# A change to a kernel

A Trainium2 kernel in Tile for eight cores. Each change is traced through the code before it is run; then its result is given, and at the end why.

## The inputs

From the reference program:

~~~python
kernel_name = 'mk_decoder_postln_d1_seqx_r8_0bf160'
~~~

The reference program's inputs, by name, type and shape, before any split over the cores:

~~~text
x: bfloat16 [8, 128, 512]
ctx_4096: bfloat16 [8, 128, 512]
mask_1x1xSxS2_ff0: bfloat16 [1, 1, 128, 128]
L0_xattn_q_proj_w: bfloat16 [4096, 512]
L0_xattn_k_proj_w: bfloat16 [1024, 512]
L0_xattn_v_proj_w: bfloat16 [1024, 512]
L0_xattn_o_proj_w: bfloat16 [512, 4096]
L0_xattn_q_norm_w: bfloat16 [128]
L0_xattn_k_norm_w: bfloat16 [128]
L0_ffn_gate_w: bfloat16 [513, 3]
L0_ffn_gate_b: bfloat16 [3]
L0_ffn_w1: bfloat16 [3, 512, 512]
L0_ffn_b1: bfloat16 [3, 512]
L0_ffn_w2: bfloat16 [3, 512, 512]
L0_ffn_b2: bfloat16 [3, 512]
~~~

## The kernel

This version passes the check below.

~~~python
import numpy as np
import ml_dtypes
import concourse.bass as bass
from concourse import mybir
from concourse.kernels.custom_comms.mesh import (
    tile_mesh_allgather_device,
    tile_mesh_alltoall_device,
)
AX = ("core_a", "core_b", "hbm")
GROUPS = [list(range(8))]
ACT = mybir.ActivationFunctionType
ALU = mybir.AluOpType
X = mybir.AxisListType.X
BF = mybir.dt.bfloat16
F32 = mybir.dt.float32
def input_shard_spec():
    return {
        "x": (None, None, AX),
        "ctx_4096": (AX, None, None),
        "L0_xattn_q_proj_w": (AX, None),
        "L0_xattn_k_proj_w": (AX, None),
        "L0_xattn_v_proj_w": (AX, None),
        "L0_xattn_o_proj_w": (None, AX),
    }
def _constants():
    i = np.arange(128)
    eye = np.eye(128)
    block = np.where((i[:, None] % 16) == (i[None, :] % 16), 0.0, -1e30)
    cb = np.concatenate([eye, 2 * eye, block], axis=1).astype(ml_dtypes.bfloat16)
    ones = np.ones((128, 128))
    row0 = np.zeros((128, 128))
    row0[0] = 1
    vis = int(128 * 0.3)
    tv = np.zeros((128, 2))
    tv[vis:, 0] = 1.0 / ((128 - vis) * 512)
    tv[:vis, 1] = 1.0 / (vis * 512)
    cf = np.concatenate([ones, row0, tv], axis=1).astype(np.float32)
    return cb, cf
def kernel(tc, ins, outs):
    nc = tc.nc
    cb_np, cf_np = _constants()
    cb_dram = nc.inline_tensor(cb_np, name="consts_bf16")
    cf_dram = nc.inline_tensor(cf_np, name="consts_f32")
    x, ctx = ins["x"], ins["ctx_4096"]
    out = outs[0]
    with (
        tc.sbuf_pool(name="once", bufs=1) as pool,
        tc.sbuf_pool(name="work", bufs=3) as work,
        tc.psum_pool(name="ps", bufs=1) as ps,
        tc.manual_schedule(
            engines={
                mybir.EngineType.PE, mybir.EngineType.Activation, mybir.EngineType.DVE, mybir.EngineType.SP,
            }
        ),
    ):
        def after(inst, point):
            tc.add_manual_dep(
                inst.ins, point.ins.name,
                mybir.DependencyInfo(mybir.DependencyClass.Sync, mybir.DependencyReason.DATA),
                reason="spread the loads",
            )
        def pst(name, tag):
            bufs = {"q": 2, "s": 2, "o": 1, "x": 1, "m": 1}[tag]
            return ps.tile([128, 512], F32, name=name, tag=tag, bufs=bufs)
        tbank = ps.tile([128, 2, 512], BF, name="tbank")
        turn = [0]
        def bft(name, tag):
            if tag == "t":
                turn[0] ^= 1
                return tbank[:, turn[0], :]
            bufs = {"q": 2, "s": 2, "o": 1, "x": 1, "m": 1}[tag]
            return ps.tile([128, 1024], BF, name=name, tag=tag, bufs=bufs)
        chain = [None]
        def pl(inst):
            if chain[0] is not None:
                tc.add_manual_dep(
                    inst.ins, chain[0].name,
                    mybir.DependencyInfo(mybir.DependencyClass.NoSync, mybir.DependencyReason.DATA),
                    reason="Pool order",
                )
            chain[0] = inst.ins
            return inst
        def send(kind, dst, src, stream):
            def go():
                if kind == "gather":
                    tile_mesh_allgather_device(
                        tc, dst, src, "R p f -> S p R f", replica_groups=GROUPS, stream=stream
                    )
                else:
                    tile_mesh_alltoall_device(tc, dst, src, replica_groups=GROUPS, stream=stream)
            if chain[0] is None:
                go()
            else:
                with tc.issue_after(chain[0]):
                    go()
            for ins in reversed(nc.cur_bb.bb.instructions):
                if isinstance(ins, mybir.InstRemoteDMABroadcastHostgenTriggerAnt):
                    chain[0] = ins
                    break
        cb = pool.tile([128, 384], BF, name="cb")
        xs = pool.tile([128, 8, 64], BF, name="xs")
        cx = pool.tile([128, 512], BF, name="cx")
        wk = pool.tile([128, 512], BF, name="wk")
        wv = pool.tile([128, 512], BF, name="wv")
        wq = pool.tile([128, 4, 512], BF, name="wq")
        wo = pool.tile([128, 4, 512], BF, name="wo")
        cf = pool.tile([128, 258], F32, name="cf")
        msk = pool.tile([128, 128], BF, name="msk")
        w1 = pool.tile([128, 3, 4, 512], BF, name="w1")
        w2 = pool.tile([128, 3, 4, 512], BF, name="w2")
        nw = pool.tile([128, 2], BF, name="nw")
        b1 = pool.tile([128, 3, 4], BF, name="b1")
        b2 = pool.tile([1, 3 * 512], BF, name="b2")
        gw = pool.tile([128, 4, 3], BF, name="gw")
        gl = pool.tile([1, 6], BF, name="gl")
        nc.sync.dma_start(out=xs[:], in_=x.rearrange("b c l -> c b l"))
        nc.scalar.dma_start(out=cb[:], in_=cb_dram[:, :])
        nc.sync.dma_start(out=cx[:], in_=ctx[0])
        nc.scalar.dma_start(out=wk[:], in_=ins["L0_xattn_k_proj_w"][:, :])
        nc.scalar.dma_start(out=wv[:], in_=ins["L0_xattn_v_proj_w"][:, :])
        nc.sync.dma_start(
            out=wq[:], in_=ins["L0_xattn_q_proj_w"].rearrange("(h d) i -> d h i", h=4)
        )
        nc.sync.dma_start(out=nw[:, 0:1], in_=ins["L0_xattn_q_norm_w"][:].unsqueeze(1))
        nc.sync.dma_start(out=nw[:, 1:2], in_=ins["L0_xattn_k_norm_w"][:].unsqueeze(1))
        nc.sync.dma_start(out=msk[:], in_=ins["mask_1x1xSxS2_ff0"][0, 0])
        def load(dst, src_ap, point):
            after(nc.sync.dma_start(out=dst, in_=src_ap), point)
        ident, ident2, block = cb[:, 0:128], cb[:, 128:256], cb[:, 256:384]
        ones_f, row0_f, tv = cf[:, 0:128], cf[:, 128:256], cf[:, 256:258]
        mhalf = pool.tile([128, 8], F32, name="mhalf")
        nc.vector.memset(mhalf[:], -0.5)
        base_e = pool.tile([128, 3], F32, name="base_e")
        nc.vector.memset(base_e[:], float(np.e))
        ones_row = pool.tile([1, 128], BF, name="ones_row")
        nc.vector.memset(ones_row[:], 1.0)
        ones_col = pool.tile([128, 1], BF, name="ones_col")
        nc.vector.memset(ones_col[:], 1.0)
        nc.scalar.preload_act_table_set("exp_and_others")
        xr = pool.tile([128, 4, 8, 16], BF, name="xr")
        nc.vector.tensor_copy(xr[:], xs[:].rearrange("c n (g l) -> c g n l", g=4))
        xrf = xr[:].rearrange("c g n l -> c g (n l)")
        def xg(g):
            return xrf[:, g, :]
        def transposes(src, name, tag):
            t = bft(name, tag)
            for k in range(4):
                nc.tensor.transpose(t[:, 128 * k : 128 * (k + 1)], src(k), ident)
            return t[:, 0:512].rearrange("p (k d) -> p k d", k=4)
        sm = pool.tile([128, 4, 128], F32, name="sm")
        nmx = pool.tile([128, 4], F32, name="nmx")
        p1 = pool.tile([128, 4, 128], BF, name="p1")
        sum1 = pool.tile([128, 4], F32, name="sum1")
        r1 = pool.tile([128, 4], F32, name="r1")
        pn1 = pool.tile([128, 4, 128], BF, name="pn1")
        pt1 = pool.tile([128, 512], BF, name="pt1")
        xt = pool.tile([128, 4, 128], BF, name="xt")
        ysend = pool.tile([128, 8, 64], BF, name="ysend")
        grs = []
        for hf in range(2):
            gr = pst(f"gr{hf}", "s")
            for g in (0, 1):
                nc.tensor.matmul(
                    gr[:, 128 * g : 128 * (g + 1)], xg(2 * hf + g), xg(2 * hf + g), start=True, stop=True
                )
            grs.append(gr)
        cxt = pool.tile([128, 4, 128], BF, name="cxt")
        cx_ps = transposes(lambda k: cx[:, 128 * k : 128 * (k + 1)], "cx_ps", "o")
        nc.scalar.copy(cxt[:], cx_ps)
        cxa = pool.tile([128, 8, 512], BF, name="cxa")
        send("gather", cxa[:], cxt[:].rearrange("p k t -> p (k t)"), "ctx")
        cxa_v = cxa[:].rearrange("p r (k t) -> p r k t", k=4)
        xt_ps = transposes(xg, "xt_ps", "t")
        for hf in range(2):
            hs = slice(2 * hf, 2 * hf + 2)
            nc.vector.scalar_tensor_tensor(
                sm[:, hs, :], grs[hf][:, 0:256].rearrange("p (g m) -> p g m", g=2),
                float(1.0 / np.sqrt(128.0)), block.unsqueeze(1).broadcast_to([128, 2, 128]),
                ALU.mult, ALU.add,
            )
            nc.vector.tensor_reduce(nmx[:, hs], sm[:, hs, :], X, ALU.max, negate=True)
            for g in (2 * hf, 2 * hf + 1):
                nc.scalar.activation(
                    p1[:, g, :], sm[:, g, :], ACT.Exp, bias=nmx[:, g : g + 1], accum_out=sum1[:, g : g + 1]
                )
        nc.vector.tensor_copy(xt[:], xt_ps)
        wkv = pool.tile([128, 4, 256], BF, name="wkv")
        wk_ps = transposes(lambda k: wk[:, 128 * k : 128 * (k + 1)], "wk_ps", "m")
        wv_ps = transposes(lambda k: wv[:, 128 * k : 128 * (k + 1)], "wv_ps", "o")
        y_pss, pt_pss = [], []
        for hf in range(2):
            y_ps = pst(f"y_ps{hf}", "q")
            nc.tensor.matmul(
                y_ps[:, 0:256], ident2, xrf[:, 2 * hf : 2 * hf + 2].rearrange("c g f -> c (g f)"),
                start=True, stop=False,
            )
            y_pss.append(y_ps)
        for hf in range(2):
            hs = slice(2 * hf, 2 * hf + 2)
            nc.vector.reciprocal(r1[:, hs], sum1[:, hs])
            for g in (2 * hf, 2 * hf + 1):
                nc.vector.tensor_scalar(pn1[:, g, :], p1[:, g, :], r1[:, g : g + 1], None, ALU.mult)
        nc.scalar.copy(wkv[:, :, 0:128], wk_ps)
        for hf in range(2):
            pt_ps = bft(f"pt_ps{hf}", "t")
            for g in (2 * hf, 2 * hf + 1):
                nc.tensor.transpose(pt_ps[:, 128 * (g % 2) : 128 * (g % 2 + 1)], pn1[:, g, :], ident)
            nc.vector.tensor_copy(pt1[:, 256 * hf : 256 * (hf + 1)], pt_ps[:, 0:256])
        for hf in range(2):
            for g in (2 * hf, 2 * hf + 1):
                gs = slice(128 * g, 128 * (g + 1))
                nc.tensor.matmul(
                    y_pss[hf][:, 128 * (g % 2) : 128 * (g % 2 + 1)], xt[:, g, :], pt1[:, gs],
                    start=False, stop=(g % 2 == 1),
                )
            y_out = ysend[:].rearrange("c n (g l) -> c g n l", g=4)[:, 2 * hf : 2 * hf + 2]
            y_in = y_pss[hf][:, 0:256].rearrange("c (g n l) -> c g n l", g=2, n=8)
            if hf:
                y_done = nc.vector.tensor_copy(y_out, y_in)
            else:
                nc.scalar.copy(y_out, y_in)
        nc.scalar.copy(wkv[:, :, 128:256], wv_ps)
        yr = pool.tile([128, 8, 64], BF, name="yr")
        send("a2a", yr[:], ysend[:], "y")
        load(wo[:], ins["L0_xattn_o_proj_w"].rearrange("(a n) j -> n a j", a=4), y_done)
        nwf = pool.tile([128, 1], F32, name="nwf")
        nc.vector.tensor_scalar(nwf[:], nw[:, 0:1], float(1.0 / np.sqrt(128.0)), None, ALU.mult)
        nc.vector.tensor_tensor(nwf[:], nwf[:], nw[:, 1:2], ALU.mult)
        wqt = pool.tile([128, 4, 4, 128], BF, name="wqt")
        for h in range(4):
            t = transposes(lambda k, h=h: wq[:, h, 128 * k : 128 * (k + 1)], f"wq_ps{h}", "t" if h % 2 else "m")
            if h % 2:
                nc.scalar.copy(wqt[:, h], t)
            else:
                nc.vector.tensor_copy(wqt[:, h], t)
        kv = pool.tile([128, 8, 256], BF, name="kv")
        ksq = pool.tile([128, 8], F32, name="ksq")
        krs = pool.tile([128, 8], F32, name="krs")
        kn = pool.tile([128, 8, 128], BF, name="kn")
        kt = pool.tile([128, 8, 128], BF, name="kt")
        def kv_proj(bp):
            kp = pst(f"kv_ps{bp}", "q" if bp < 2 else "s")
            for j in range(2):
                for k in range(4):
                    nc.tensor.matmul(
                        kp[:, 256 * j : 256 * (j + 1)], cxa_v[:, 2 * bp + j, k, :], wkv[:, k, :],
                        start=(k == 0), stop=(k == 3),
                    )
            nc.scalar.copy(kv[:, 2 * bp : 2 * bp + 2, :].rearrange("p b f -> p (b f)"), kp[:])
        def k_squares(bp):
            for b in (2 * bp, 2 * bp + 1):
                junk = work.tile([128, 128], BF, name="junk")
                nc.vector.scalar_tensor_tensor(
                    junk[:], kv[:, b, 0:128], 1.0 / 128, kv[:, b, 0:128], ALU.mult, ALU.mult,
                    accum_out=ksq[:, b : b + 1],
                )
        def k_scale(q):
            c4 = slice(4 * q, 4 * q + 4)
            nc.vector.tensor_scalar(ksq[:, c4], ksq[:, c4], 1e-5, None, ALU.add)
            pl(nc.gpsimd.tensor_tensor(krs[:, c4], ksq[:, c4], mhalf[:, 0:4], ALU.pow))
            for b in range(4 * q, 4 * q + 4):
                if b % 2:
                    nc.scalar.activation(kn[:, b, :], kv[:, b, 0:128], ACT.Copy, scale=krs[:, b : b + 1])
                else:
                    nc.vector.tensor_scalar(kn[:, b, :], kv[:, b, 0:128], krs[:, b : b + 1], None, ALU.mult)
        def k_transpose(q):
            t = bft(f"kt_ps{q}", "t")
            for j in range(4):
                nc.tensor.transpose(t[:, 128 * j : 128 * (j + 1)], kn[:, 4 * q + j, :], ident)
            nc.vector.tensor_scalar(
                kt[:, 4 * q : 4 * q + 4, :].rearrange("p b t -> p (b t)"), t[:, 0:512], nwf[:], None, ALU.mult
            )
        wot = pool.tile([128, 4, 4, 128], BF, name="wot")
        def wo_transpose(h):
            t = transposes(lambda k: wo[:, k, 128 * h : 128 * (h + 1)], f"wo_ps{h}", "o" if h % 2 else "m")
            if h % 2:
                nc.scalar.copy(wot[:, h], t)
            else:
                nc.vector.tensor_copy(wot[:, h], t)
        def stats(src, name):
            st = pool.tile([128, 6], F32, name=name + "_st")
            nc.vector.bn_stats(st[:], src)
            mv = pool.tile([128, 2], F32, name=name + "_mv")
            nc.vector.bn_aggr(mv[:], st[:])
            return mv
        def rstd(mv, name):
            ve = pool.tile([128, 1], F32, name=name + "_ve")
            rs = pool.tile([128, 1], F32, name=name + "_rs")
            nc.vector.tensor_scalar(ve[:], mv[:, 1:2], 1e-5, None, ALU.add)
            pl(nc.gpsimd.tensor_tensor(rs[:], ve[:], mhalf[:, 0:1], ALU.pow))
            return rs
        kv_proj(0)
        yrf = yr[:].rearrange("p r l -> p (r l)")
        mv1 = stats(yrf, "ln1")
        yc = pool.tile([128, 512], BF, name="yc")
        nc.vector.tensor_scalar(yc[:], yrf, mv1[:, 0:1], None, ALU.subtract)
        yt = pool.tile([128, 4, 128], BF, name="yt")
        yt_ps = transposes(lambda k: yc[:, 128 * k : 128 * (k + 1)], "yt_ps", "t")
        yt_done = nc.vector.tensor_copy(yt[:], yt_ps)
        ev1 = pool.tile([128, 1], F32, name="ev1")
        nc.vector.tensor_scalar(ev1[:], mv1[:, 1:2], 1e-5, 1e-5, ALU.add, ALU.mult)
        ya = pool.tile([128, 8, 512], BF, name="ya")
        send("gather", ya[:], yt[:].rearrange("p k t -> p (k t)"), "x1")
        ya_v = ya[:].rearrange("p r (k t) -> p r k t", k=4)
        va = pool.tile([128, 8, 1], F32, name="va")
        send("gather", va[:], ev1[:], "var")
        rs1 = rstd(mv1, "ln1")
        kv_proj(1)
        k_squares(0)
        kv_proj(2)
        k_squares(1)
        k_scale(0)
        wo_transpose(0)
        wo_transpose(1)
        kv_proj(3)
        k_transpose(0)
        wo_transpose(2)
        k_squares(2)
        wo_transpose(3)
        k_squares(3)
        k_scale(1)
        woa = []
        for h in range(4):
            w = pool.tile([128, 8, 512], BF, name=f"woa{h}")
            send("gather", w[:], wot[:, h].rearrange("p k n -> p (k n)"), f"wo{h}")
            woa.append(w)
        x1f = pool.tile([128, 512], F32, name="x1f")
        x1h = pool.tile([128, 512], BF, name="x1h")
        x1l = pool.tile([128, 512], BF, name="x1l")
        nc.vector.tensor_scalar(x1f[:], yrf, mv1[:, 0:1], rs1[:], ALU.subtract, ALU.mult)
        nc.vector.tensor_copy(x1h[:], x1f[:])
        nc.vector.tensor_tensor(x1l[:], x1f[:], x1h[:], ALU.subtract)
        xo = pst("xo", "x")
        qts, q2s, sps, rqs, pes, smes, pns, pts = {}, {}, {}, {}, {}, {}, {}, {}
        ots, oas = {}, {}
        def u_q(u):
            h, th = divmod(u, 2)
            qp = pst(f"q_ps{u}", "q")
            for k in range(4):
                nc.tensor.matmul(
                    qp[:], wqt[:, h, k, :], ya_v[:, 4 * th : 4 * th + 4, k, :], start=(k == 0), stop=(k == 3)
                )
            qt = work.tile([128, 512], BF, name="qt", bufs=4)
            q2 = work.tile([128, 512], BF, name="q2", bufs=3)
            nc.scalar.copy(qt[:], qp[:])
            pl(nc.gpsimd.tensor_tensor(q2[:], qt[:], qt[:], ALU.mult))
            qts[u], q2s[u] = qt, q2
        def u_sumsq(u):
            th = u % 2
            qs = pst(f"qs{u}", "m")
            for i in range(4):
                nc.tensor.matmul(
                    qs[:, i : i + 1], q2s[u][:, 128 * i : 128 * (i + 1)], ones_col[:], start=True, stop=True
                )
            qms = work.tile([128, 4], F32, name="qms")
            nc.vector.scalar_tensor_tensor(
                qms[:], qs[:, 0:4], 1.0 / 128, va[:, 4 * th : 4 * th + 4, 0], ALU.mult, ALU.add
            )
            rq = work.tile([128, 4], F32, name="rq")
            pl(nc.gpsimd.tensor_tensor(rq[:], qms[:], mhalf[:, 0:4], ALU.pow))
            rqs[u] = rq
        def u_scores(u):
            th = u % 2
            sp = pst(f"s_ps{u}", "s")
            for i in range(4):
                nc.tensor.matmul(
                    sp[:, 128 * i : 128 * (i + 1)], qts[u][:, 128 * i : 128 * (i + 1)], kt[:, 4 * th + i, :],
                    start=True, stop=True,
                )
            sps[u] = sp
        def u_softmax(u):
            sl = work.tile([128, 4, 128], F32, name="sl", bufs=2)
            for i in range(4):
                nc.vector.scalar_tensor_tensor(
                    sl[:, i, :], sps[u][:, 128 * i : 128 * (i + 1)], rqs[u][:, i : i + 1], msk[:],
                    ALU.mult, ALU.add,
                )
            nm = work.tile([128, 4], F32, name="nm")
            nc.vector.tensor_reduce(nm[:], sl[:], X, ALU.max, negate=True)
            pe = work.tile([128, 4, 128], BF, name="pe")
            sme = work.tile([128, 4], F32, name="sme")
            for i in range(4):
                nc.scalar.activation(
                    pe[:, i, :], sl[:, i, :], ACT.Exp, bias=nm[:, i : i + 1], accum_out=sme[:, i : i + 1]
                )
            pes[u], smes[u] = pe, sme
        def u_norm(u):
            rse = work.tile([128, 4], F32, name="rse")
            nc.vector.reciprocal(rse[:], smes[u][:])
            pn = work.tile([128, 4, 128], BF, name="pn")
            for i in range(4):
                nc.vector.tensor_scalar(pn[:, i, :], pes[u][:, i, :], rse[:, i : i + 1], None, ALU.mult)
            pns[u] = pn
        def u_transpose(u):
            tp = bft(f"p_ps{u}", "t")
            for i in range(4):
                nc.tensor.transpose(tp[:, 128 * i : 128 * (i + 1)], pns[u][:, i, :], ident)
            pt = work.tile([128, 512], BF, name="pt")
            nc.vector.tensor_copy(pt[:], tp[:, 0:512])
            pts[u] = pt
        def u_av(u):
            h, th = divmod(u, 2)
            if th == 0:
                ots[h] = pool.tile([128, 8, 128], BF, name=f"ot{h}")
            op = pst(f"o_ps{u}", "o")
            for i in range(4):
                nc.tensor.matmul(
                    op[:, 128 * i : 128 * (i + 1)], kv[:, 4 * th + i, 128:256],
                    pts[u][:, 128 * i : 128 * (i + 1)], start=True, stop=True,
                )
            done = nc.scalar.copy(
                ots[h][:, 4 * th : 4 * th + 4, :].rearrange("p b t -> p (b t)"), op[:]
            )
            if th == 1:
                oas[h] = pool.tile([128, 8, 128], BF, name=f"oa{h}")
                send("a2a", oas[h][:], ots[h][:], f"o{h}")
            return done
        def o_proj(h, lo, hi):
            for r in range(lo, hi):
                nc.tensor.matmul(
                    xo[:], oas[h][:, r, :], woa[h][:, r, :], start=False, stop=(h == 3 and r == 7)
                )
        u_q(0)
        k_transpose(1)
        u_q(1)
        nc.tensor.matmul(xo[:], ident, x1h[:], start=True, stop=False)
        nc.tensor.matmul(xo[:], ident, x1l[:], start=False, stop=False)
        u_sumsq(0)
        filler = {5: [(0, 0, 4)], 6: [(0, 4, 8)], 7: [(1, 0, 4)], 8: [(1, 4, 8)]}
        ffn_loads = {
            3: [(w1, "L0_ffn_w1", 2), (w1, "L0_ffn_w1", 0)],
            4: [(w1, "L0_ffn_w1", 1), (w2, "L0_ffn_w2", 2)],
            5: [(w2, "L0_ffn_w2", 0), (w2, "L0_ffn_w2", 1)],
        }
        for s in range(9):
            if s + 1 < 8:
                u_sumsq(s + 1)
            if s < 8:
                u_scores(s)
            if s + 2 < 8:
                u_q(s + 2)
            if s < 8:
                u_softmax(s)
            for f in filler.get(s, ()):
                o_proj(*f)
            if s >= 1:
                u_norm(s - 1)
                u_transpose(s - 1)
                done = u_av(s - 1)
                for dst, src_name, e in ffn_loads.get(s, ()):
                    load(dst[:, e], ins[src_name][e].rearrange("(k p) f -> p k f", p=128), done)
                if s == 3:
                    load(cf[:], cf_dram[:, :], done)
                    load(b1[:], ins["L0_ffn_b1"].rearrange("e (k p) -> p e k", p=128), done)
                    load(b2[:], ins["L0_ffn_b2"][:, :].flatten().unsqueeze(0), done)
                    load(gw[:], ins["L0_ffn_gate_w"][0:512, :].rearrange("(k p) e -> p k e", p=128), done)
                    load(gl[:, 0:3], ins["L0_ffn_gate_w"][512:513, :], done)
                    load(gl[:, 3:6], ins["L0_ffn_gate_b"][:].unsqueeze(0), done)
        nc.scalar.preload_act_table_set("gelu_and_others")
        o_proj(2, 0, 8)
        b1f = pool.tile([128, 3, 4], F32, name="b1f")
        nc.vector.tensor_copy(b1f[:], b1[:])
        b1h = pool.tile([128, 4], F32, name="b1h")
        nc.vector.tensor_scalar(b1h[:], b1[:, 2, :], 0.5, None, ALU.mult)
        gp = pool.tile([128, 8], F32, name="gp")
        nc.vector.memset(gp[:], -1.0)
        o_proj(3, 0, 8)
        yes = {}
        for e, tag in ((2, "s"), (0, "s"), (1, "m")):
            yes[e] = pst(f"ye_ps{e}", tag)
            nc.tensor.matmul(
                yes[e][:], ones_row[:], b2[:, 512 * e : 512 * (e + 1)], start=True, stop=False
            )
        mv2 = stats(xo[:], "ln2")
        rs2 = rstd(mv2, "ln2")
        x2b = pool.tile([128, 512], BF, name="x2b")
        x2t = pool.tile([128, 4, 128], BF, name="x2t")
        nc.vector.tensor_scalar(x2b[:], xo[:], mv2[:, 0:1], rs2[:], ALU.subtract, ALU.mult)
        x2_ps = transposes(lambda k: x2b[:, 128 * k : 128 * (k + 1)], "x2_ps", "t")
        nc.vector.tensor_copy(x2t[:], x2_ps)
        x2f = pool.tile([128, 512], F32, name="x2f")
        nc.vector.tensor_scalar(x2f[:], xo[:], mv2[:, 0:1], rs2[:], ALU.subtract, ALU.mult)
        ra = pool.tile([128, 1], F32, name="ra")
        nc.vector.tensor_reduce(ra[:], x2f[:], X, ALU.add, apply_absolute_value=True)
        tvr = pool.tile([128, 2], F32, name="tvr")
        nc.vector.tensor_scalar(tvr[:], tv, ra[:], None, ALU.mult)
        hps = {}
        def expert_in(e, tag):
            hps[e] = pst(f"h_ps{e}", tag)
            for f in range(4):
                for k in range(4):
                    nc.tensor.matmul(
                        hps[e][:, 128 * f : 128 * (f + 1)], w1[:, e, k, 128 * f : 128 * (f + 1)],
                        x2t[:, k, :], start=(k == 0), stop=(k == 3),
                    )
        ats = {e: pool.tile([128, 4, 128], BF, name=f"at{e}") for e in range(3)}
        def expert_act(e):
            for f in range(4):
                hsl = hps[e][:, 128 * f : 128 * (f + 1)]
                at = ats[e][:, f, :]
                if e == 0:
                    nc.scalar.activation(at, hsl, ACT.Tanh, bias=b1f[:, 0, f : f + 1])
                elif e == 1:
                    nc.scalar.activation(at, hsl, ACT.Gelu, bias=b1f[:, 1, f : f + 1])
                else:
                    th = work.tile([128, 128], F32, name="th")
                    nc.scalar.activation(th[:], hsl, ACT.Tanh, bias=b1h[:, f : f + 1], scale=0.5)
                    hb = work.tile([128, 128], F32, name="hb")
                    nc.vector.tensor_scalar(hb[:], hsl, b1f[:, 2, f : f + 1], 0.5, ALU.add, ALU.mult)
                    nc.vector.scalar_tensor_tensor(at, th[:], 1.0, hb[:], ALU.add, ALU.mult)
        def expert_out(e):
            for f in range(4):
                nc.tensor.matmul(yes[e][:], ats[e][:, f, :], w2[:, e, f, :], start=False, stop=(f == 3))
        expert_in(2, "q")
        rp = pst("r_ps", "o")
        for k in range(4):
            nc.tensor.matmul(rp[:, 2:5], x2t[:, k, :], gw[:, k, :], start=(k == 0), stop=(k == 3))
        nc.tensor.matmul(rp[:, 5:11], ones_row[:], gl[:], start=True, stop=True)
        nc.tensor.matmul(rp[:, 0:2], ones_f, tvr[:], start=True, stop=True)
        expert_act(2)
        expert_in(0, "q")
        expert_act(0)
        rr = pool.tile([128, 16], F32, name="rr")
        nc.vector.tensor_copy(rr[:, 0:11], rp[:, 0:11])
        ratio = pool.tile([128, 1], F32, name="ratio")
        nc.vector.tensor_scalar(ratio[:], rr[:, 1:2], 1e-8, None, ALU.add)
        nc.vector.reciprocal(ratio[:], ratio[:])
        nc.vector.tensor_tensor(ratio[:], ratio[:], rr[:, 0:1], ALU.mult)
        lg = pool.tile([128, 3], F32, name="lg")
        nc.vector.scalar_tensor_tensor(lg[:], rr[:, 5:8], ratio[:], rr[:, 8:11], ALU.mult, ALU.add)
        nc.vector.tensor_tensor(lg[:], lg[:], rr[:, 2:5], ALU.add)
        lmx = pool.tile([128, 1], F32, name="lmx")
        nc.vector.tensor_reduce(lmx[:], lg[:], X, ALU.max)
        nc.vector.tensor_scalar(lg[:], lg[:], lmx[:], None, ALU.subtract)
        pl(nc.gpsimd.tensor_tensor(gp[:, 0:3], base_e[:], lg[:], ALU.pow))
        expert_in(1, "q")
        expert_act(1)
        expert_out(2)
        gsum = pool.tile([128, 1], F32, name="gsum")
        nc.vector.tensor_reduce(gsum[:], gp[:, 0:3], X, ALU.add)
        nc.vector.reciprocal(gsum[:], gsum[:])
        nc.vector.tensor_scalar(gp[:, 0:3], gp[:, 0:3], gsum[:], None, ALU.mult)
        top = pool.tile([128, 8], F32, name="top")
        nc.vector.max(top[:], gp[:])
        p0_ps = pst("p0_ps", "o")
        nc.tensor.matmul(p0_ps[:, 0:4], row0_f, gp[:, 0:4], start=True, stop=True)
        expert_out(0)
        den = pool.tile([128, 1], F32, name="den")
        nc.vector.scalar_tensor_tensor(den[:], top[:, 0:1], 1e-8, top[:, 1:2], ALU.add, ALU.add)
        nc.vector.reciprocal(den[:], den[:])
        tw = pool.tile([128, 2], F32, name="tw")
        nc.vector.tensor_scalar(tw[:], top[:, 0:2], den[:], None, ALU.mult)
        p0 = pool.tile([128, 4], F32, name="p0")
        nc.vector.tensor_copy(p0[:], p0_ps[:, 0:4])
        cc = pool.tile([128, 3], F32, name="cc")
        nc.vector.tensor_tensor(cc[:, 0:2], p0[:, 1:3], p0[:, 0:2], ALU.is_gt)
        nc.vector.tensor_tensor(cc[:, 2:3], p0[:, 2:3], p0[:, 0:1], ALU.is_gt)
        rk = pool.tile([128, 3], F32, name="rk")
        nc.vector.tensor_tensor(rk[:, 0:1], cc[:, 0:1], cc[:, 2:3], ALU.add)
        nc.vector.scalar_tensor_tensor(rk[:, 1:2], cc[:, 1:2], 1.0, cc[:, 0:1], ALU.add, ALU.subtract)
        nc.vector.scalar_tensor_tensor(rk[:, 2:3], rk[:, 0:1], -1.0, rk[:, 1:2], ALU.mult, ALU.subtract)
        nc.vector.tensor_scalar(rk[:, 2:3], rk[:, 2:3], 3.0, None, ALU.add)
        g1 = pool.tile([128, 3], F32, name="g1")
        nc.vector.tensor_scalar(g1[:], rk[:], 0.0, tw[:, 0:1], ALU.is_equal, ALU.mult)
        g2 = pool.tile([128, 3], F32, name="g2")
        nc.vector.tensor_scalar(g2[:], rk[:], 1.0, tw[:, 1:2], ALU.is_equal, ALU.mult)
        gg = pool.tile([128, 3], F32, name="gg")
        nc.vector.tensor_tensor(gg[:], g1[:], g2[:], ALU.add)
        expert_out(1)
        acc = x2f
        for e in (2, 0, 1):
            nxt = pool.tile([128, 512], F32, name=f"acc{e}")
            nc.vector.scalar_tensor_tensor(nxt[:], yes[e][:], gg[:, e : e + 1], acc[:], ALU.mult, ALU.add)
            acc = nxt
        mv3 = stats(acc[:], "ln3")
        rs3 = rstd(mv3, "ln3")
        for hf in range(2):
            res = pool.tile([128, 256], BF, name=f"res{hf}")
            cs = slice(256 * hf, 256 * (hf + 1))
            nc.vector.tensor_scalar(res[:], acc[:, cs], mv3[:, 0:1], rs3[:], ALU.subtract, ALU.mult)
            alls = pool.tile([128, 8, 256], BF, name=f"alls{hf}")
            send("gather", alls[:], res[:], f"out{hf}")
            (nc.scalar if hf else nc.sync).dma_start(
                out=out[:, :, cs].rearrange("b c l -> c b l"), in_=alls[:]
            )
~~~

## The check

Each version is built for the chip and then run in the instruction-level simulator with its race detector on. The run must end, and the outputs must be finite and agree with the reference within bounds. A version can fail by a data race, a semaphore race, a deadlock, NaN or inf, wrong values, a read of memory that it has not written, or a refusal by the build. The simulator fills memory that was never written with NaN and refuses most reads of bytes that still belong to an earlier tile. Tile gives a tile its slot at its first write; tiles of one tag take their slots in the order in which the code first writes them, while other ready work may be reordered; a deadlock over slots is found when the kernel is built. The race detector takes semaphore waits and drains, with what follows from them, as order. Queue order serves between TensorE's matmuls and transposes, except in the row-tile case below; on another engine it does not order a compute instruction's write after an earlier compute instruction's read, whatever the distance. It also counts as data races, when nothing orders them, two engines on one PSUM bank and 32-partition quadrant, reads included; two matmuls from different row tiles of one tiling mode into one bank and quadrant; and two Pool instructions in which different Q7 cores both read or both write the same 16 partitions, the cores being counted from each operand's start partition. A wait on an engine's compute instruction covers its earlier compute instructions. Most reads of SBUF or PSUM bytes last written under another tensor's name are refused, padding included.

## Change 1, to the kernel above

~~~diff
--- before.py
+++ after.py
@@ -117,7 +117,7 @@
         nc.scalar.dma_start(out=cb[:], in_=cb_dram[:, :])
         nc.sync.dma_start(out=cx[:], in_=ctx[0])
         nc.scalar.dma_start(out=wk[:], in_=ins["L0_xattn_k_proj_w"][:, :])
-        nc.scalar.dma_start(out=wv[:], in_=ins["L0_xattn_v_proj_w"][:, :])
+        nc.sync.dma_start(out=wv[:], in_=ins["L0_xattn_v_proj_w"][:, :])
         nc.sync.dma_start(
             out=wq[:], in_=ins["L0_xattn_q_proj_w"].rearrange("(h d) i -> d h i", h=4)
         )
@@ -132,11 +132,13 @@
         nc.vector.memset(mhalf[:], -0.5)
         base_e = pool.tile([128, 3], F32, name="base_e")
         nc.vector.memset(base_e[:], float(np.e))
+        epst = pool.tile([128, 1], F32, name="epst")
+        nc.vector.memset(epst[:], 1e-5)
         ones_row = pool.tile([1, 128], BF, name="ones_row")
         nc.vector.memset(ones_row[:], 1.0)
         ones_col = pool.tile([128, 1], BF, name="ones_col")
         nc.vector.memset(ones_col[:], 1.0)
-        nc.scalar.preload_act_table_set("exp_and_others")
+        nc.scalar.preload_act_table_set("natural_log_exp_and_others")
         xr = pool.tile([128, 4, 8, 16], BF, name="xr")
         nc.vector.tensor_copy(xr[:], xs[:].rearrange("c n (g l) -> c g n l", g=4))
         xrf = xr[:].rearrange("c g n l -> c g (n l)")
@@ -186,7 +188,6 @@
         nc.vector.tensor_copy(xt[:], xt_ps)
         wkv = pool.tile([128, 4, 256], BF, name="wkv")
         wk_ps = transposes(lambda k: wk[:, 128 * k : 128 * (k + 1)], "wk_ps", "m")
-        wv_ps = transposes(lambda k: wv[:, 128 * k : 128 * (k + 1)], "wv_ps", "o")
         y_pss, pt_pss = [], []
         for hf in range(2):
             y_ps = pst(f"y_ps{hf}", "q")
@@ -219,6 +220,7 @@
                 y_done = nc.vector.tensor_copy(y_out, y_in)
             else:
                 nc.scalar.copy(y_out, y_in)
+        wv_ps = transposes(lambda k: wv[:, 128 * k : 128 * (k + 1)], "wv_ps", "o")
         nc.scalar.copy(wkv[:, :, 128:256], wv_ps)
         yr = pool.tile([128, 8, 64], BF, name="yr")
         send("a2a", yr[:], ysend[:], "y")
@@ -227,14 +229,15 @@
         nc.vector.tensor_scalar(nwf[:], nw[:, 0:1], float(1.0 / np.sqrt(128.0)), None, ALU.mult)
         nc.vector.tensor_tensor(nwf[:], nwf[:], nw[:, 1:2], ALU.mult)
         wqt = pool.tile([128, 4, 4, 128], BF, name="wqt")
-        for h in range(4):
-            t = transposes(lambda k, h=h: wq[:, h, 128 * k : 128 * (k + 1)], f"wq_ps{h}", "t" if h % 2 else "m")
+        def wq_transpose(h):
+            t = transposes(lambda k: wq[:, h, 128 * k : 128 * (k + 1)], f"wq_ps{h}", "t" if h % 2 else "m")
             if h % 2:
                 nc.scalar.copy(wqt[:, h], t)
             else:
                 nc.vector.tensor_copy(wqt[:, h], t)
         kv = pool.tile([128, 8, 256], BF, name="kv")
         ksq = pool.tile([128, 8], F32, name="ksq")
+        kln = pool.tile([128, 8], F32, name="kln")
         krs = pool.tile([128, 8], F32, name="krs")
         kn = pool.tile([128, 8, 128], BF, name="kn")
         kt = pool.tile([128, 8, 128], BF, name="kt")
@@ -256,8 +259,8 @@
                 )
         def k_scale(q):
             c4 = slice(4 * q, 4 * q + 4)
-            nc.vector.tensor_scalar(ksq[:, c4], ksq[:, c4], 1e-5, None, ALU.add)
-            pl(nc.gpsimd.tensor_tensor(krs[:, c4], ksq[:, c4], mhalf[:, 0:4], ALU.pow))
+            nc.scalar.activation(kln[:, c4], ksq[:, c4], ACT.Ln, bias=epst[:])
+            nc.scalar.activation(krs[:, c4], kln[:, c4], ACT.Exp, scale=-0.5)
             for b in range(4 * q, 4 * q + 4):
                 if b % 2:
                     nc.scalar.activation(kn[:, b, :], kv[:, b, 0:128], ACT.Copy, scale=krs[:, b : b + 1])
@@ -289,49 +292,62 @@
             nc.vector.tensor_scalar(ve[:], mv[:, 1:2], 1e-5, None, ALU.add)
             pl(nc.gpsimd.tensor_tensor(rs[:], ve[:], mhalf[:, 0:1], ALU.pow))
             return rs
+        wq_transpose(0)
+        wq_transpose(1)
         kv_proj(0)
         yrf = yr[:].rearrange("p r l -> p (r l)")
         mv1 = stats(yrf, "ln1")
         yc = pool.tile([128, 512], BF, name="yc")
         nc.vector.tensor_scalar(yc[:], yrf, mv1[:, 0:1], None, ALU.subtract)
-        yt = pool.tile([128, 4, 128], BF, name="yt")
-        yt_ps = transposes(lambda k: yc[:, 128 * k : 128 * (k + 1)], "yt_ps", "t")
-        yt_done = nc.vector.tensor_copy(yt[:], yt_ps)
+        yt = pool.tile([128, 514], BF, name="yt")
         ev1 = pool.tile([128, 1], F32, name="ev1")
         nc.vector.tensor_scalar(ev1[:], mv1[:, 1:2], 1e-5, 1e-5, ALU.add, ALU.mult)
-        ya = pool.tile([128, 8, 512], BF, name="ya")
-        send("gather", ya[:], yt[:].rearrange("p k t -> p (k t)"), "x1")
-        ya_v = ya[:].rearrange("p r (k t) -> p r k t", k=4)
+        nc.vector.tensor_copy(yt[:, 512:513], ev1[:])
+        nc.vector.tensor_tensor(yt[:, 513:514], ev1[:], yt[:, 512:513], ALU.subtract)
+        yt_ps = transposes(lambda k: yc[:, 128 * k : 128 * (k + 1)], "yt_ps", "t")
+        nc.vector.tensor_copy(yt[:, 0:512].rearrange("p (k t) -> p k t", k=4), yt_ps)
+        ya = pool.tile([128, 8, 514], BF, name="ya")
+        send("gather", ya[:], yt[:], "x1")
+        ya_v = ya[:, :, 0:512].rearrange("p r (k t) -> p r k t", k=4)
         va = pool.tile([128, 8, 1], F32, name="va")
-        send("gather", va[:], ev1[:], "var")
-        rs1 = rstd(mv1, "ln1")
-        kv_proj(1)
-        k_squares(0)
-        kv_proj(2)
-        k_squares(1)
-        k_scale(0)
-        wo_transpose(0)
-        wo_transpose(1)
-        kv_proj(3)
-        k_transpose(0)
-        wo_transpose(2)
-        k_squares(2)
-        wo_transpose(3)
-        k_squares(3)
-        k_scale(1)
-        woa = []
-        for h in range(4):
-            w = pool.tile([128, 8, 512], BF, name=f"woa{h}")
-            send("gather", w[:], wot[:, h].rearrange("p k n -> p (k n)"), f"wo{h}")
-            woa.append(w)
+        ln1 = pool.tile([128, 1], F32, name="ln1")
+        rs1 = pool.tile([128, 1], F32, name="rs1")
+        nc.scalar.activation(ln1[:], mv1[:, 1:2], ACT.Ln, bias=epst[:])
+        nc.scalar.activation(rs1[:], ln1[:], ACT.Exp, scale=-0.5)
         x1f = pool.tile([128, 512], F32, name="x1f")
         x1h = pool.tile([128, 512], BF, name="x1h")
         x1l = pool.tile([128, 512], BF, name="x1l")
+        kv_proj(1)
+        k_squares(0)
+        wq_transpose(2)
+        k_squares(1)
+        k_scale(0)
+        kv_proj(2)
+        k_transpose(0)
+        wq_transpose(3)
+        wo_transpose(0)
+        k_squares(2)
+        kv_proj(3)
+        wo_transpose(1)
+        k_squares(3)
+        k_scale(1)
         nc.vector.tensor_scalar(x1f[:], yrf, mv1[:, 0:1], rs1[:], ALU.subtract, ALU.mult)
-        nc.vector.tensor_copy(x1h[:], x1f[:])
-        nc.vector.tensor_tensor(x1l[:], x1f[:], x1h[:], ALU.subtract)
+        pl(nc.gpsimd.tensor_copy(x1h[:], x1f[:]))
+        pl(nc.gpsimd.tensor_tensor(x1l[:], x1f[:], x1h[:], ALU.subtract))
+        wo_transpose(2)
+        wo_transpose(3)
+        k_transpose(1)
+        woa = []
+        def wo_send(hp):
+            w = pool.tile([128, 8, 1024], BF, name=f"woa{hp}")
+            send(
+                "gather", w[:], wot[:, 2 * hp : 2 * hp + 2].rearrange("p h k n -> p (h k n)"), f"wo{hp}"
+            )
+            woa.append(w[:].rearrange("p r (h j) -> p r h j", h=2))
+        wo_send(0)
+        wo_send(1)
         xo = pst("xo", "x")
-        qts, q2s, sps, rqs, pes, smes, pns, pts = {}, {}, {}, {}, {}, {}, {}, {}
+        qts, q2s, sps, rqs, pes, smes, pns, tps, pts = ({} for _ in range(9))
         ots, oas = {}, {}
         def u_q(u):
             h, th = divmod(u, 2)
@@ -340,8 +356,8 @@
                 nc.tensor.matmul(
                     qp[:], wqt[:, h, k, :], ya_v[:, 4 * th : 4 * th + 4, k, :], start=(k == 0), stop=(k == 3)
                 )
-            qt = work.tile([128, 512], BF, name="qt", bufs=4)
-            q2 = work.tile([128, 512], BF, name="q2", bufs=3)
+            qt = work.tile([128, 512], BF, name="qt", bufs=5)
+            q2 = work.tile([128, 512], BF, name="q2", bufs=4)
             nc.scalar.copy(qt[:], qp[:])
             pl(nc.gpsimd.tensor_tensor(q2[:], qt[:], qt[:], ALU.mult))
             qts[u], q2s[u] = qt, q2
@@ -352,11 +368,11 @@
                 nc.tensor.matmul(
                     qs[:, i : i + 1], q2s[u][:, 128 * i : 128 * (i + 1)], ones_col[:], start=True, stop=True
                 )
-            qms = work.tile([128, 4], F32, name="qms")
+            qms = work.tile([128, 4], F32, name="qms", bufs=4)
             nc.vector.scalar_tensor_tensor(
                 qms[:], qs[:, 0:4], 1.0 / 128, va[:, 4 * th : 4 * th + 4, 0], ALU.mult, ALU.add
             )
-            rq = work.tile([128, 4], F32, name="rq")
+            rq = work.tile([128, 4], F32, name="rq", bufs=4)
             pl(nc.gpsimd.tensor_tensor(rq[:], qms[:], mhalf[:, 0:4], ALU.pow))
             rqs[u] = rq
         def u_scores(u):
@@ -395,8 +411,10 @@
             tp = bft(f"p_ps{u}", "t")
             for i in range(4):
                 nc.tensor.transpose(tp[:, 128 * i : 128 * (i + 1)], pns[u][:, i, :], ident)
+            tps[u] = tp
+        def u_pt(u):
             pt = work.tile([128, 512], BF, name="pt")
-            nc.vector.tensor_copy(pt[:], tp[:, 0:512])
+            nc.vector.tensor_copy(pt[:], tps[u][:, 0:512])
             pts[u] = pt
         def u_av(u):
             h, th = divmod(u, 2)
@@ -418,44 +436,50 @@
         def o_proj(h, lo, hi):
             for r in range(lo, hi):
                 nc.tensor.matmul(
-                    xo[:], oas[h][:, r, :], woa[h][:, r, :], start=False, stop=(h == 3 and r == 7)
+                    xo[:], oas[h][:, r, :], woa[h // 2][:, r, h % 2, :], start=False, stop=(h == 3 and r == 7)
                 )
         u_q(0)
-        k_transpose(1)
         u_q(1)
+        nc.vector.tensor_tensor(va[:], ya[:, :, 512:513], ya[:, :, 513:514], ALU.add)
+        u_sumsq(0)
+        u_scores(0)
+        u_q(2)
         nc.tensor.matmul(xo[:], ident, x1h[:], start=True, stop=False)
         nc.tensor.matmul(xo[:], ident, x1l[:], start=False, stop=False)
-        u_sumsq(0)
+        u_sumsq(1)
         filler = {5: [(0, 0, 4)], 6: [(0, 4, 8)], 7: [(1, 0, 4)], 8: [(1, 4, 8)]}
         ffn_loads = {
-            3: [(w1, "L0_ffn_w1", 2), (w1, "L0_ffn_w1", 0)],
-            4: [(w1, "L0_ffn_w1", 1), (w2, "L0_ffn_w2", 2)],
-            5: [(w2, "L0_ffn_w2", 0), (w2, "L0_ffn_w2", 1)],
+            2: [(w1, "L0_ffn_w1", 2), (w1, "L0_ffn_w1", 0)],
+            3: [(w1, "L0_ffn_w1", 1), (w2, "L0_ffn_w2", 2)],
+            4: [(w2, "L0_ffn_w2", 0), (w2, "L0_ffn_w2", 1)],
         }
-        for s in range(9):
+        for s in range(10):
+            if s + 2 < 8:
+                u_sumsq(s + 2)
             if s + 1 < 8:
-                u_sumsq(s + 1)
-            if s < 8:
-                u_scores(s)
-            if s + 2 < 8:
-                u_q(s + 2)
+                u_scores(s + 1)
+            if s + 3 < 8:
+                u_q(s + 3)
             if s < 8:
                 u_softmax(s)
-            for f in filler.get(s, ()):
-                o_proj(*f)
-            if s >= 1:
-                u_norm(s - 1)
-                u_transpose(s - 1)
-                done = u_av(s - 1)
-                for dst, src_name, e in ffn_loads.get(s, ()):
+            if 0 <= s - 2 < 8:
+                u_pt(s - 2)
+                done = u_av(s - 2)
+                for dst, src_name, e in ffn_loads.get(s - 2, ()):
                     load(dst[:, e], ins[src_name][e].rearrange("(k p) f -> p k f", p=128), done)
-                if s == 3:
+                if s - 2 == 2:
                     load(cf[:], cf_dram[:, :], done)
                     load(b1[:], ins["L0_ffn_b1"].rearrange("e (k p) -> p e k", p=128), done)
                     load(b2[:], ins["L0_ffn_b2"][:, :].flatten().unsqueeze(0), done)
                     load(gw[:], ins["L0_ffn_gate_w"][0:512, :].rearrange("(k p) e -> p k e", p=128), done)
                     load(gl[:, 0:3], ins["L0_ffn_gate_w"][512:513, :], done)
                     load(gl[:, 3:6], ins["L0_ffn_gate_b"][:].unsqueeze(0), done)
+            if 0 <= s - 1 < 8:
+                u_norm(s - 1)
+            for f in filler.get(s, ()):
+                o_proj(*f)
+            if 0 <= s - 1 < 8:
+                u_transpose(s - 1)
         nc.scalar.preload_act_table_set("gelu_and_others")
         o_proj(2, 0, 8)
         b1f = pool.tile([128, 3, 4], F32, name="b1f")
~~~

### Trace

1. Hunks in order.
 - `wv` load moves from the ACT queue to the SP queue.
 - `epst` [128,1] F32 is added and set to 1e-5; the first table set becomes `natural_log_exp_and_others`.
 - `wv_ps` (tag "o") moves behind the `ysend` copies.
 - The `wq` loop becomes `wq_transpose(h)`; `kln` is added.
 - `k_scale` computes `krs` by Ln then Exp on ScalarE.
 - `yt` and `ya` widen to 514 columns, carrying the variance as two bf16 halves; stream "var" goes. `rs1` comes from Ln/Exp. `x1h`, `x1l` move to Pool. The kv/wq/wo order changes, and four wo gathers become two of 1024 columns.
 - `qt` gets 5 slots, `q2` 4, `qms` and `rq` 4. `u_transpose` is split from `u_pt`.
 - The main loop runs ten trips with deeper skew, and the FFN loads are re-keyed.

2. wv. `nc.sync.dma_start(out=wv[:], ...)` still precedes its only reader, the `wv_ps` transposes, and writes the same tile. Tag "o" (one bank) runs cx_ps, wv_ps, wo_ps1, wo_ps3, o_ps0. cx_ps ends at `nc.scalar.copy(cxt[:], cx_ps)`, and wv_ps at `nc.scalar.copy(wkv[:, :, 128:256], wv_ps)`, which stands directly after its transposes. Each reader is traced before the next writer, so the slot order holds no cycle. `wkv` is complete before `kv_proj(0)`.

3. Tables. Are Exp, Ln and Copy all live together? The Trainium skill's ScalarE page says this set holds both exp and ln, and that cheap functions such as copy are in every set. `gelu_and_others` is still preloaded after the loop. The bias `epst[:]` is a [128,1] SBUF operand, written by the memset before use.

4. k_scale arithmetic: `Ln(ksq + 1e-5)`, then `Exp(-0.5 * kln)`, equals (ksq+1e-5)^-0.5. `ksq` is a mean of squares, so the Ln argument is at least 1e-5: no NaN. The old code added the epsilon into `ksq` in place; nothing else reads `ksq`. For q=0, columns 0:4 are written by `k_squares(0)` and `k_squares(1)`, both before `k_scale(0)`, with `kv_proj(0)` and `kv_proj(1)` earlier. For q=1, `k_squares(2)` and `(3)` follow `kv_proj(2)` and `(3)`. `krs` is produced and partly consumed on ScalarE; these are tile accesses, for which the framework generates the waits.

5. Tag "m": wk_ps, wq_ps0, wq_ps2, wo_ps0, wo_ps2, qs0 and on. wk_ps ends at the ACT copy before the y copies; the others end at a DVE copy inside their own function. wq_transpose is called for 0, 1, 2, 3, so all of `wqt` is written before `u_q(0)`. wo_transpose is called for 0 to 3 before `wo_send(0)`.

6. tbank halves. The turn goes xt 1, pt0 0, pt1 1, wq1 0, yt 1, kt0 0, wq3 1, kt1 0, p_ps0 1. Both halves lie in one 2 KiB bank and one tile. Can PE write one half while DVE reads the other? The framework serialises same-bank pairs of two engines within a tensor, so no. In the loop at s=2, `u_pt(0)` reads half 1, then `u_transpose(1)` writes half 0; at s=3 `u_pt(1)` reads half 0, then `u_transpose(2)` writes half 1. No half is overwritten before its read, and transposes do not accumulate, so cleared bits are harmless.

7. Variance path. `yt[:, 512:513]` receives bf16(ev1), and column 513 the remainder `ev1 - hi`. Columns 0:512 come from `yt_ps`. All 514 columns are written before `send("gather", ya[:], yt[:], "x1")`. On arrival, `va` = hi + lo in F32, about 16 bits of precision on a small epsilon term. The inputs are [128,8,1] each and the output is [128,8,1]. It stands before `u_sumsq(0)`, the first reader of `va`. The removed "var" gather has no other reader. A row of `ya` is 1028 bytes, so matmul slices start 4-byte aligned. The body of the gather helper is not printed; the passing code used widths 512, 256 and 1 with it.

8. Pool operands. `x1h` is F32 to bf16 and `x1l` is F32 minus bf16, all SBUF, all from partition 0 over 128 partitions. The GPSIMD page warns that consecutive Pool instructions do not order different cores; here core k reads only the partitions it wrote itself, and the `x1h` read is also a tracked tile dependency. `x1f` is written on DVE after `rs1`. Pool's chain is x1 trigger, x1h, x1l, wo0, wo1, q2: each waits only on work traced earlier.

9. wo layout. `wot[:, 2*hp:2*hp+2]` flattens as (h k n), 1024 columns. The received tile is viewed as `p r (h j)` with h=2, and `woa[h // 2][:, r, h % 2, :]` is [128,512]. For h=3: woa[1], second half. This matches the old `wo3` data. Bytes are 2×16 KiB against 4×8 KiB, unchanged.

10. Loop slots. Before the loop: u_q 0, 1, 2; sumsq 0, 1; scores 0.
 - s=0: sumsq(2), scores(1), u_q(3), softmax(0). "s" holds s_ps0 and s_ps1: two slots. `qt` holds 0 to 3.
 - s=4: sumsq(6) takes rq slot of rq2, read by softmax(2) at s=2. scores(5) takes the slot of s_ps3, read at s=3. u_q(7) takes qt slot of qt2, read by scores(2) at s=1, and the q2 slot of q2_3, read by sumsq(3) at s=1. softmax(4) takes the pe slot of pe1, read at s=2. `pn3` replaces pn0, transposed at s=1.
 - s=9: u_pt(7), u_av(7); nothing else.
 Is any slot held by a tile whose last reader is traced later than the new first write? None was found in these trips. `qp` (tag "q", two slots) is freed by its own copy.

11. Output projection. `oas[0]` comes from u_av(1) at s=3, used at s=5. `oas[1]` comes at s=5, used at s=7. `oas[2]` at s=7 and `oas[3]` at s=9 are used after the loop. `xo` opens with `start=True` on x1h before every o_proj, in its own bank. Loads keyed 2, 3, 4 fire at s=4, 5, 6, and `s - 2 == 2` loads cf, b1, b2, gw and gl. All are issued once, before the FFN.

12. Names: nine dicts for nine names. `rstd` still serves ln2 and ln3. SBUF growth is about 2.2 KiB, from qt, q2, ya and small tiles; a rough sum of the printed tiles is near 190 KiB, not close to the 208 KiB usable.

13. Weighing. No certain fault and no schedule-dependent fault came out. The riskiest new access is the split of `u_transpose` and `u_pt` over one shared bank, closed by both halves being views of the single `tbank` tile with `u_pt(s - 2)` traced before `u_transpose(s - 1)`. The remaining doubt is the unseen gather helper at width 514. The forecast is a pass.

Verdict before the run: it passes the check (chance of passing: 86 in 100).

### Result

The version passed the check.

## Why change 1 passed

A near version produced NaN or inf:

~~~text
concourse.bass_interp.WorkerFailure: Worker process crashed during simulation: 7 (exit code 1)
Worker 7 raised bass_rust.NonfiniteError: yt_269 has 1 nan elements, 0.0015199416342412452%
~~~

From that version to this one:

~~~diff
--- before.py
+++ after.py
@@ -301,7 +301,8 @@
         nc.vector.tensor_scalar(yc[:], yrf, mv1[:, 0:1], None, ALU.subtract)
         yt = pool.tile([128, 514], BF, name="yt")
-        nc.vector.tensor_scalar(
-            yt[:, 512:514].bitcast(F32), mv1[:, 1:2], 1e-5, 1e-5, ALU.add, ALU.mult
-        )
+        ev1 = pool.tile([128, 1], F32, name="ev1")
+        nc.vector.tensor_scalar(ev1[:], mv1[:, 1:2], 1e-5, 1e-5, ALU.add, ALU.mult)
+        nc.vector.tensor_copy(yt[:, 512:513], ev1[:])
+        nc.vector.tensor_tensor(yt[:, 513:514], ev1[:], yt[:, 512:513], ALU.subtract)
         yt_ps = transposes(lambda k: yc[:, 128 * k : 128 * (k + 1)], "yt_ps", "t")
         nc.vector.tensor_copy(yt[:, 0:512].rearrange("p (k t) -> p k t", k=4), yt_ps)
@@ -440,5 +441,5 @@
         u_q(0)
         u_q(1)
-        nc.vector.tensor_copy(va[:], ya[:, :, 512:514].bitcast(F32))
+        nc.vector.tensor_tensor(va[:], ya[:, :, 512:513], ya[:, :, 513:514], ALU.add)
         u_sumsq(0)
         u_scores(0)
~~~

The easiest place to break was the variance that travels in the last two columns of the bf16 tile `yt`. The lines that keep it right are `nc.vector.tensor_copy(yt[:, 512:513], ev1[:])` and `nc.vector.tensor_tensor(yt[:, 513:514], ev1[:], yt[:, 512:513], ALU.subtract)`. Each column then holds a finite bf16 number, a high part and its remainder, and `ALU.add` rebuilds the value in F32.

The near version wrote raw F32 bits through `yt[:, 512:514].bitcast(F32)`. The top half of a finite F32 has a finite exponent as bf16, but the low half is arbitrary mantissa bits. Where its eight exponent bits are all ones and its fraction is not zero, it reads as NaN.

The message fits: `yt` has 128 × 514 = 65,792 elements, and one of them is 0.00152 %. A single NaN also speaks against an unwritten column. The read that met it is not named; likely it is the "x1" gather's, as bf16.

The deciding rule is read from the message's count: the simulator judged `yt` as bf16 elements, so bits that are only carried had to be finite in bf16 too. The message does not show whether the tile's dtype or that of the reading access decides. A plain byte copy would probably carry the bits unharmed on a chip; not run.

The trace in hindsight. Step 7 decided it: it followed both halves, "bf16(ev1), and column 513 the remainder", and the F32 sum that rebuilds `va`. It closed their order and precision, but it did not ask whether the carried bits could be non-finite. Step 13 named the shared `tbank` instead as the riskiest access; the near run failed at `yt`. Recounted, step 5 is loose in one detail, since the `qs` tiles end at a DVE `scalar_tensor_tensor` in `u_sumsq`, not at a copy. Step 7 rested on the gather helper, whose body is not printed, at width 514; the pass settles that doubt for the simulator. No second fault was named.

To carry over. When F32 values ride in spare columns of a bf16 tile, check that every column is a finite bf16 number: bitcast F32 bits can put a NaN pattern in the low half, while a high part plus remainder does not.
